# Dense node term of the first 48 chunks kept in SBUF, sharing its memory with the setup tensors

A Trainium2 kernel in raw Bass, reviewed for correctness before it was run.

## The reference

~~~python
import numpy as np
import jax
import jax.numpy as jnp
def _softmax(x, axis=-1):
    return jax.nn.softmax(x, axis=axis)
def _gelu(x):
    return jax.nn.gelu(x, approximate=True)
def _silu(x):
    return jax.nn.silu(x)
def _sigmoid(x):
    return jax.nn.sigmoid(x)
def _layernorm(x, axis=-1, eps=1e-05):
    m = jnp.mean(x, axis=axis, keepdims=True)
    v = jnp.var(x, axis=axis, keepdims=True)
    return (x - m) / jnp.sqrt(v + eps)
def _scatter_add(tgt, idx, src, axis=0):
    return tgt.at[idx].add(src)
def _segment_sum(src, seg, n):
    return jax.ops.segment_sum(src, seg, n)
kernel_name = 'mk_gnn_preln_d1_gnn_r64_70a215'
def setup_inputs(seed: int=0):
    np.random.seed(seed)
    _w = jnp.asarray
    def _rec_inputs():
        import jax
        import jax.numpy as jnp
        _gk = jax.random.key(seed)
        x = -0.000202 + 1 * jax.random.normal(jax.random.fold_in(_gk, 1), (100000, 64), jnp.float32)
        _s = jax.random.randint(jax.random.fold_in(_gk, 2), (25000,), 0, 100000, jnp.int32)
        _d = jax.random.randint(jax.random.fold_in(_gk, 3), (25000,), 0, 100000, jnp.int32)
        _loop = jnp.arange(100000, dtype=jnp.int32)
        src = jnp.concatenate([_s, _d, _loop])
        dst = jnp.concatenate([_d, _s, _loop])
        _o = jnp.argsort(dst, stable=True)
        src = src[_o]
        dst = dst[_o]
        return (x, src, dst)
    x, src, dst = _rec_inputs()
    def _L0_gnn_setup():
        import jax, jax.numpy as jnp
        import numpy as np
        N = 100000
        D = 64
        H = 128
        E = 25000
        key = jax.random.key(seed)
        k_nodes, k_edges, k_w1, k_w2 = jax.random.split(key, 4)
        nodes = jax.random.normal(k_nodes, (N, D), dtype=jnp.float32)
        edges = jax.random.randint(k_edges, (E, 2), 0, N, dtype=jnp.int32)
        W1 = jax.random.normal(k_w1, (2 * D, H), dtype=jnp.float32) * (1.0 / np.sqrt(2 * D))
        b1 = jnp.zeros((H,), dtype=jnp.float32)
        W2 = jax.random.normal(k_w2, (H, D), dtype=jnp.float32) * (1.0 / np.sqrt(H))
        b2 = jnp.zeros((D,), dtype=jnp.float32)
        return {'nodes': nodes, 'edges': edges, 'W1': W1, 'b1': b1, 'W2': W2, 'b2': b2}
    _L0_gnn_all = _L0_gnn_setup()
    _L0_gnn_in = {k: v for k, v in _L0_gnn_all.items() if k in ('W1', 'b1', 'W2', 'b2')}
    del _L0_gnn_all
    return {'x': x, 'src': src, 'dst': dst, 'L0_gnn_W1': _L0_gnn_in['W1'], 'L0_gnn_b1': _L0_gnn_in['b1'], 'L0_gnn_W2': _L0_gnn_in['W2'], 'L0_gnn_b2': _L0_gnn_in['b2']}
def reference(x, src, dst, L0_gnn_W1, L0_gnn_b1, L0_gnn_W2, L0_gnn_b2):
    import jax
    import jax.numpy as jnp
    def _L0_gnn_ref(nodes, edges, W1, b1, W2, b2):
        import jax, jax.numpy as jnp
        import numpy as np
        N = 100000
        D = 64
        H = 128
        E = 25000
        i = edges[:, 0]
        j = edges[:, 1]
        h_i = nodes[i]
        h_j = nodes[j]
        def mlp(x):
            return jax.nn.relu(x @ W1 + b1) @ W2 + b2
        m_ij = mlp(jnp.concatenate([h_i, h_j], axis=-1))
        m_ji = mlp(jnp.concatenate([h_j, h_i], axis=-1))
        out = nodes + jax.ops.segment_sum(m_ij, i, num_segments=N) + jax.ops.segment_sum(m_ji, j, num_segments=N)
        return out
    edge_index_t = jnp.stack([src, dst], axis=1)
    h = jnp.maximum(_layernorm(x, axis=-1), 0.0)
    x = x + _L0_gnn_ref(h, edge_index_t, L0_gnn_W1, L0_gnn_b1, L0_gnn_W2, L0_gnn_b2)
    return x
_drawn_inputs = setup_inputs
def setup_inputs(seed=0):
    import zlib
    import numpy as np
    out = dict(_drawn_inputs(seed))
    spreads = {'L0_gnn_b1': (0.0, 0.1), 'L0_gnn_b2': (0.0, 0.1)}
    factors = {}
    for name, (base, spread) in spreads.items():
        noise = np.random.default_rng([zlib.crc32(name.encode()), seed]).standard_normal(out[name].shape)
        drawn = base * np.exp(spread * noise) if base else spread * noise
        out[name] = jnp.asarray(drawn.astype(out[name].dtype))
    for name, factor in factors.items():
        out[name] = (out[name] * factor).astype(out[name].dtype)
    return out
~~~

## The kernel before

This version passed the check below.

Parts that the change does not touch are left out, as marked.

~~~python
from contextlib import ExitStack
import concourse.bass as bass
from concourse import mybir
F32 = mybir.dt.float32
BF16 = mybir.dt.bfloat16
I32 = mybir.dt.int32
ALU = mybir.AluOpType
ACT = mybir.ActivationFunctionType
AX = mybir.AxisListType
P = 128
BANK = 512
ENDS = 2
TILES = 2
SLOTS = TILES * ENDS
PER_ROUND = 2
PARTS = 3
EPS = 1e-5
FAR = 1 << 23
def gnn_layer(
    nc: bass.Bass,
    x: bass.AP,
    src: bass.AP,
    dst: bass.AP,
    W1: bass.AP,
    b1: bass.AP,
    W2: bass.AP,
    b2: bass.AP,
    out: bass.AP,
):
    N, D = x.shape
    E = src.shape[0]
    H = W1.shape[1]
    assert H == P and 2 * D == P
    ROUND = PER_ROUND * TILES
    COLS = -(-E // P)
    COLS += -COLS % ROUND
    LAST = E - (P - 1) * COLS
    assert 1 < LAST <= COLS
    BITS = COLS.bit_length()
    assert N << BITS < 1 << 31
    BLOCKS = -(-(COLS + 4 * TILES) * ENDS // P)
    WIDE = BLOCKS * P // ENDS
    R = 8
    CHUNK = P * R
    NCH = -(-N // CHUNK)
    NCH += NCH % 2
    OVER = NCH * CHUNK - N
    assert 0 <= OVER <= CHUNK
    LEAST = NCH + 2
    AHEAD = 2 * PER_ROUND
    MOST = COLS // ROUND
    assert LEAST < MOST
    SPREAD = 2 * ROUND
    TAIL = LEAST * ROUND - SPREAD
    TAIL_W = WIDE - TAIL
    TAIL_BLOCK = TAIL * ENDS // P
    assert (TAIL + SPREAD) * ENDS <= (TAIL_BLOCK + 1) * P and P * TAIL_W < 1 << 24
    FILL = 25
    NF = N // (P * FILL)
    REST = N - NF * P * FILL
    REST_P = 32
    REST_R = REST // REST_P
    assert REST_P * REST_R == REST and REST_R <= FILL
    FC = 2
    FB = 3
    STEPS = (NCH - FC) // FC
    assert STEPS % FB == 0 and NCH % FC == 0
    acc = nc.dram_tensor("accumulator", [N + ENDS * P, D], F32).ap()
    dense = nc.dram_tensor("dense", [NCH * CHUNK, D], F32).ap()
    tile_rows = nc.dram_tensor("tile_rows", [WIDE * ENDS, P], F32).ap()
    tail_rows = nc.dram_tensor("tail_rows", [P * TAIL_W, ENDS], F32).ap()
    with ExitStack() as ctx:
        def sb(name, shape, dt=F32):
            return ctx.enter_context(nc.sbuf_tensor(name, shape, dt))
        def sem(name):
            return ctx.enter_context(nc.semaphore(name))
        ident = sb("ident", [P, P])
        ones = sb("ones", [P, P])
        before = sb("before", [P, P], BF16)
        spare = sb("spare", [P, SLOTS])
        column = sb("column", [P, COLS])
        eps = sb("eps", [P, 1])
        root_of = sb("root_of", [P, 1])
        w1 = sb("w1", [P, H])
        w1x = sb("w1x", [P, H])
        w1s = sb("w1s", [P, H])
        w2 = sb("w2", [P, D])
        b1c = sb("b1c", [P, 1])
        b2r = sb("b2r", [P, D])
        b2_part = sb("b2_part", [P, PARTS, D], BF16)
        b2_rest = sb("b2_rest", [P, D])
        b2_own = sb("b2_own", [P, D])
        b2s = sb("b2s", [P, SLOTS, D], BF16)
        ones_b = sb("ones_b", [P, P], BF16)
        s_raw = sb("s_raw", [P, COLS], I32)
        d_raw = sb("d_raw", [P, COLS], I32)
        d_next = sb("d_next", [P, COLS], I32)
        loop_e = sb("loop_e", [P, COLS])
        drop = sb("drop", [P, COLS])
        keep = sb("keep", [P, COLS])
        shift_i = sb("shift_i", [P, COLS], I32)
        packed = sb("packed", [P, 2, COLS], I32)
        moves = sb("moves", [P, COLS], I32)
        edges = sb("edges", [P, WIDE, ENDS])
        turned_list = sb("turned_list", [P, BLOCKS, P])
        counts = sb("counts", [P, 2])
        kept = sb("kept", [P, 1])
        flags = sb("flags", [P, 4])
        zeros = sb("zeros", [P, ENDS, D])
        b2_fill = sb("b2_fill", [P, FILL, D])
        rounds_f = sb("rounds_f", [1, 2])
        rounds_i = sb("rounds_i", [1, 2], I32)
        rank = sb("rank", [P, SPREAD])
        stay = sb("stay", [P, SPREAD])
        none = sb("none", [P, 1])
        tail_n = sb("tail_n", [P, P])
        upto = sb("upto", [P, P])
        tail_end = sb("tail_end", [P, P])
        ended = sb("ended", [P, SPREAD, P])
        ended_at = sb("ended_at", [P, SPREAD, P])
        whose = sb("whose", [P, SPREAD])
        its_first = sb("its_first", [P, SPREAD])
        row = sb("row", [P, SPREAD])
        row_is = sb("row_is", [P, SPREAD])
        fits = sb("fits", [P, 1])
        row_i = sb("row_i", [P, SPREAD], I32)
        g_idx = [sb(f"g_idx{u}", [P, SLOTS], I32) for u in range(2)]
        s_idx = [sb(f"s_idx{u}", [P, SLOTS], I32) for u in range(2)]
        rows = [sb(f"rows{u}", [P, SLOTS, D]) for u in range(2)]
        upd = [sb(f"upd{u}", [P, SLOTS, D]) for u in range(2)]
        ends = [sb(f"ends{u}", [P, SLOTS, P]) for u in range(2)]
        same = [sb(f"same{u}", [P, SLOTS, P], BF16) for u in range(2)]
# ... lines 133 to 157 left out
        n_hid = sb("n_hid", [P, 2, BANK])
        n_out = sb("n_out", [P, R, D])
        fs = [sb(f"fs{b}", [P, FC, R, D]) for b in range(FB)]
        fn = [sb(f"fn{b}", [P, FC, R, D]) for b in range(FB)]
        bank = [ctx.enter_context(nc.psum_tensor(f"bank{b}", [P, BANK], F32)) for b in range(8)]
        E_TURN, E_HID, E_MSG, E_UPD, N_TURN, N_HID, N_MSG = bank[0], bank[1], bank[2], bank[3], bank[4], bank[5:7], bank[7]
# ... lines 164 to 228 left out
        n_out_set = sem("n_out_set")
        n_stored = sem("n_stored")
        n_out_free = sem("n_out_free")
        f_in = [sem(f"f_in{b}") for b in range(FB)]
        f_stored = [sem(f"f_stored{b}") for b in range(FB)]
        f_out_set = sem("f_out_set")
        COUNTED = 7
        FILL_MADE = COUNTED + 5
        KEPT = FILL_MADE + 6
        B2_DONE = 6 + PARTS
        LISTED = KEPT + 3 + 4 * BITS + 7
        SETUP_DONE = LISTED + 4 + 1
        N_FILLS = NF + 1
        ALL_WEIGHTS = 16 * 6
        ALL_CONSTS = 9
        GROUPS = [list(range(b, min(b + 4, BLOCKS))) for b in range(0, BLOCKS, 4)]
        assert len(GROUPS) <= 6
        block = ctx.enter_context(nc.Block())
        def flat(a):
            return a.rearrange("p s d -> p (s d)")
        def each(a):
            return a.unsqueeze(2).to_broadcast([a.shape[0], a.shape[1], D])
        def columns(k, first):
            return flat(edges[:, bass.ds(k * ROUND + first, TILES), :])
        def by_tile(a):
            return a[:].rearrange("p (t e) q -> p t e q", e=ENDS)
        def by_tile_column(k, first):
            return edges[:, bass.ds(k * ROUND + first, TILES), :]
        def by_end(a, end):
            return a[:].rearrange("p (t e) -> p t e", e=ENDS)[:, :, end]
        def messages():
            return E_MSG[:, 0:SLOTS * D].rearrange("p (s d) -> p s d", s=SLOTS)
        def more_rounds(engine):
            engine.wait_ge(rounds_set, 1)
            return engine.value_load(rounds_i[0:1, 0:1], min_val=0, max_val=MOST - LEAST)
        @block.sync
        def _(sp):
            sp.wait_ge(padded, 3)
            for raw, first in ((s_raw, src), (d_raw, dst)):
                for lo, hi in ((0, 112), (112, P - 1)):
                    sp.dma_start(raw[lo:hi, :], first[lo * COLS:hi * COLS].rearrange("(p n) -> p n", n=COLS)
                                 ).then_inc(lists_in, 16)
                sp.dma_start(raw[P - 1:P, 0:LAST], first[(P - 1) * COLS:E][None, :]).then_inc(lists_in, 16)
            for lo, hi in ((0, 112), (112, P - 1)):
                sp.dma_start(d_next[lo:hi, :], dst[lo * COLS + 1:hi * COLS + 1].rearrange("(p n) -> p n", n=COLS)
                             ).then_inc(lists_in, 16)
            sp.dma_start(d_next[P - 1:P, 0:LAST - 1], dst[(P - 1) * COLS + 1:E][None, :]).then_inc(lists_in, 16)
            sp.wait_ge(setup, FILL_MADE)
            for c in range(NF):
                sp.dma_start(acc[c * P * FILL:(c + 1) * P * FILL, :].rearrange("(p r) d -> p r d", p=P),
                             b2_fill[:]).then_inc(filled, 16)
            sp.dma_start(acc[NF * P * FILL:N, :].rearrange("(p r) d -> p r d", p=REST_P),
                         b2_fill[0:REST_P, 0:REST_R]).then_inc(filled, 16)
            sp.wait_ge(setup, LISTED)
            sp.dma_start(tail_rows.rearrange("(p n) e -> p n e", p=P), edges[:, TAIL:, :]).then_inc(tail_stored, 16)
            def load_ends(u, first_row):
                sp.dma_start(flat(ends[u][:]),
                             tile_rows[bass.ds(first_row, SLOTS), :].rearrange("s q -> (s q)").partition_broadcast(P)
                             ).then_inc(ends_in[u], 16)
            def load_x(first):
                sp.dma_start(nx[:], x[bass.ds(first, CHUNK), :].rearrange("(p r) d -> p r d", p=P)).then_inc(n_in, 16)
            def sp_round(k, load, old):
                for u in range(2):
                    sp.wait_ge(same_set, k * 2 + (u + 1))
                    load_ends(u, k * (ROUND * ENDS) + (u + 2) * SLOTS)
                if old:
                    sp.wait_ge(n_out_set, k)
                    sp.dma_start(dense[bass.ds(k * CHUNK - CHUNK, CHUNK), :].rearrange("(p r) d -> p r d", p=P),
                                 n_out[:]).then_inc(n_stored, 16)
                if load:
                    sp.wait_ge(n_xh_set, k + 1)
                    load_x(k * CHUNK + (CHUNK - OVER))
                if old:
                    sp.wait_ge(n_stored, k * 16)
                    sp.sem_inc(n_out_free, 1)
            sp.sem_inc(n_out_free, 1)
            load_x(0)
            sp.wait_ge(list_stored, 16 * len(GROUPS))
            for u in range(2):
                load_ends(u, u * SLOTS)
            more = more_rounds(sp)
            sp_round(0, True, False)
            sp.wait_ge(list_stored, 16 * (len(GROUPS) + 1))
            with sp.Fori(1, NCH - 1) as k:
                sp_round(k, True, True)
            sp_round(NCH - 1, False, True)
            sp_round(NCH, False, True)
            with sp.Fori(NCH + 1, more + LEAST) as k:
                sp_round(k, False, False)
            sp.wait_ge(all_scattered, 1)
            def load_step(b, first):
                for to, whence, at in ((fs, acc, first), (fn, dense, first + OVER)):
                    sp.dma_start(to[b][:], whence[bass.ds(at, FC * CHUNK), :].rearrange("(c p r) d -> p c r d", p=P, c=FC)
                                 ).then_inc(f_in[b], 16)
            for c in range(FC):
                start = c * CHUNK - OVER if c else 0
                for to, whence, at in ((fs, acc, start), (fn, dense, c * CHUNK)):
                    sp.dma_start(to[0][:, c], whence[at:at + CHUNK, :].rearrange("(p r) d -> p r d", p=P)
                                 ).then_inc(f_in[0], 16)
            for t in range(1, FB):
                load_step(t, FC * t * CHUNK - OVER)
            with sp.Fori(1, STEPS // FB) as k:
                for b in range(FB):
                    sp.wait_ge(f_stored[b], k * 16 + (16 if b == 0 else 0))
                    load_step(b, k * (FC * FB * CHUNK) + (FC * b * CHUNK - OVER))
            sp.wait_ge(f_stored[0], 16 * (STEPS // FB + 1))
            load_step(0, FC * STEPS * CHUNK - OVER)
        @block.gpsimd
        def _(pool):
            nc.gpsimd.memset(zeros[:], 0.0).then_inc(zeroed, 1)
            nc.gpsimd.memset(ones[:], 1.0).then_inc(consts, 1)
            nc.gpsimd.memset(eps[:], EPS).then_inc(consts, 1)
            pool.wait_ge(consts, 1)
            nc.gpsimd.affine_select(out=ident[:], in_=ones[:], compare_op=ALU.is_equal, fill=0.0, base=0,
                                    pattern=[[-1, P]], channel_multiplier=1).then_inc(consts, 1)
            nc.gpsimd.affine_select(out=before[:], in_=ones[:], compare_op=ALU.is_gt, fill=0.0, base=0,
                                    pattern=[[-1, P]], channel_multiplier=1).then_inc(consts, 1)
            nc.gpsimd.iota(column[:], [[1, COLS]], base=0, channel_multiplier=0,
                           allow_small_or_imprecise_dtypes=True).then_inc(consts, 1)
            nc.gpsimd.iota(spare[:], [[0, TILES], [P, ENDS]], base=N, channel_multiplier=1,
                           allow_small_or_imprecise_dtypes=True).then_inc(consts, 1)
            nc.gpsimd.iota(rank[:], [[P, SPREAD]], base=0, channel_multiplier=1,
                           allow_small_or_imprecise_dtypes=True).then_inc(consts, 1)
            nc.gpsimd.iota(stay[:], [[1, SPREAD]], base=0, channel_multiplier=TAIL_W,
                           allow_small_or_imprecise_dtypes=True).then_inc(consts, 1)
            nc.gpsimd.iota(none[:], [[0, 1]], base=TAIL_W - 1, channel_multiplier=TAIL_W,
                           allow_small_or_imprecise_dtypes=True).then_inc(consts, 1)
            pool.wait_ge(zeroed, 1)
            for end in range(ENDS):
                pool.dma_start(acc[N + end * P:N + (end + 1) * P, :], zeros[:, end, :]).then_inc(added[end], 16)
            pool.sem_inc(scattered, 1)
            def gather(u, s):
                pool.indirect_dma_start(
                    out=rows[u][:, s, :], out_offset=None, in_=x[:, :],
                    in_offset=bass.IndirectOffsetOnAxis(ap=g_idx[u][:, s:s + 1], axis=0)).then_inc(gathered[u], 16)
            def scatter_tile(u, t, k):
                if t == 0:
# ... lines 366 to 369 left out
                for end in range(ENDS):
                    pool.wait_ge(added[end], done)
                pool.sem_inc(scattered if t == 0 else pool_steps, 1)
                for end in range(ENDS):
                    s = ENDS * t + end
                    pool.indirect_dma_start(
                        out=acc[:, :], out_offset=bass.IndirectOffsetOnAxis(ap=s_idx[u][:, s:s + 1], axis=0),
                        in_=upd[u][:, s, :], in_offset=None, compute_op=ALU.add).then_inc(added[end], 16)
            more = more_rounds(pool)
            for i in range(AHEAD):
# ... lines 380 to 384 left out
                if i == 1:
# ... lines 386 to 389 left out
                    for c in range(SPREAD):
                        pool.indirect_dma_start(
                            out=edges[:, TAIL + c, :], out_offset=None, in_=tail_rows[:, :],
                            in_offset=bass.IndirectOffsetOnAxis(ap=row_i[:, c:c + 1], axis=0)).then_inc(tail_in, 16)
            pool.wait_ge(filled, 16 * N_FILLS)
            def pool_pair(u, k, load=True):
                if load:
                    pool.wait_ge(g_idx_set, k * 2 + (u + AHEAD + 1))
# ... lines 398 to 414 left out
        def _(act):
# ... lines 416 to 444 left out
            def sum_pair(v, m):
                act.wait_ge(scattered, m)
                act.wait_ge(e_upd_made, m)
                nc.scalar.copy(flat(upd[v][:]), E_UPD[:, 0:SLOTS * D]).then_inc(e_upd_set, 1)
            def act_slot(u, k, new, first=False):
                n, m = k * 2 + (u + 1), k * 2 + (u + 2)
                square_pair(m)
# ... lines 452 to 493 left out
            sum_pair(1, more * PER_ROUND + LEAST * PER_ROUND)
            def store_step(b, first, count):
                act.wait_ge(f_out_set, count)
                act.dma_start(out[bass.ds(first, FC * CHUNK), :].rearrange("(c p r) d -> p c r d", p=P, c=FC),
                              fs[b][:]).then_inc(f_stored[b], 16)
            act.wait_ge(f_out_set, 1)
            act.dma_start(out[0:CHUNK, :].rearrange("(p r) d -> p r d", p=P), fs[0][:, 0]).then_inc(f_stored[0], 16)
            act.wait_ge(f_stored[0], 16)
            act.dma_start(out[CHUNK - OVER:2 * CHUNK - OVER, :].rearrange("(p r) d -> p r d", p=P), fs[0][:, 1]
                          ).then_inc(f_stored[0], 16)
            for t in range(1, FB):
                store_step(t, FC * t * CHUNK - OVER, t + 1)
# ... lines 506 to 509 left out
            for b in range(FB):
                act.wait_ge(f_stored[b], 16 * (STEPS // FB + (2 if b == 0 else 0)))
        @block.vector
        def _(dve):
            count = [0]
            def step(ins):
                count[0] += 1
                ins.then_inc(setup, 1)
                dve.wait_ge(setup, count[0])
            nc.vector.memset(s_raw[:], -1).then_inc(padded, 1)
            nc.vector.memset(d_raw[:], -1).then_inc(padded, 1)
            nc.vector.memset(d_next[:], FAR).then_inc(padded, 1)
            dve.wait_ge(lists_in, 16 * 9)
            step(nc.vector.tensor_tensor(loop_e[:], s_raw[:], d_raw[:], ALU.is_equal))
# ... lines 524 to 553 left out
            for b in range(BITS):
                old, new, far = packed[:, b % 2], packed[:, (b + 1) % 2], 1 << b
                step(nc.vector.tensor_scalar(moves[:], old, 31 - b, 31, ALU.logical_shift_left,
                                             ALU.arith_shift_right))
                step(nc.vector.scalar_tensor_tensor(out=new, in0=moves[:], scalar=-1, in1=old,
                                                    op0=ALU.bitwise_xor, op1=ALU.bitwise_and))
                step(nc.vector.copy_predicated(new[:, 0:COLS - far], moves[:, far:], old[:, far:]))
                step(nc.vector.copy_predicated(d_raw[:, 0:COLS - far], moves[:, far:], d_raw[:, far:]))
            step(nc.vector.tensor_scalar(shift_i[:], packed[:, BITS % 2], BITS, None, ALU.arith_shift_right))
            step(nc.vector.tensor_copy(edges[:, 0:COLS, 0], shift_i[:]))
            step(nc.vector.tensor_copy(edges[:, 0:COLS, 1], d_raw[:]))
            step(nc.vector.tensor_copy(flat(edges[:, COLS:, :]), spare[:, 0:1].to_broadcast([P, (WIDE - COLS) * ENDS])))
            step(nc.vector.tensor_scalar(moves[:], column[:], kept[:, 0:1], None, ALU.is_ge))
            for e in range(ENDS):
                step(nc.vector.copy_predicated(edges[:, 0:COLS, e], moves[:], spare[:, 0:1].to_broadcast([P, COLS])))
            assert count[0] == LISTED
            tail_count = [0]
            def tail_step(ins):
# ... lines 572 to 575 left out
            tail_step(nc.vector.tensor_copy(tail_end[:], bank[5][:, 0:P]))
            tail_step(nc.vector.tensor_scalar(fits[:], tail_end[:, P - 1:P], float(SPREAD * P), None, ALU.is_le))
            dve.wait_ge(sums, 2)
            step(nc.vector.tensor_reduce(rounds_f[:, 0:1], bank[6][0:1, 0:P], AX.X, ALU.max))
            step(nc.vector.tensor_scalar(rounds_f[:, 1:2], rounds_f[:, 0:1], float(ROUND - 1 - LEAST * ROUND), 0.0,
                                         ALU.add, ALU.max))
            step(nc.vector.tensor_scalar(rounds_f[:, 0:1], fits[0:1, :], -1.0, 1.0, ALU.mult, ALU.add))
            step(nc.vector.tensor_tensor(rounds_i[:, 1:2], rounds_f[:, 1:2], rounds_f[:, 0:1], ALU.mult))
            nc.vector.tensor_scalar(rounds_i[:, 0:1], rounds_i[:, 1:2], ROUND.bit_length() - 1, None,
                                    ALU.arith_shift_right).then_inc(rounds_set, 1)
            step(nc.vector.tensor_tensor(w1s[:], w1[:], w1x[:], ALU.add))
            assert count[0] == SETUP_DONE
            def prepare(u, cols):
                nc.vector.tensor_scalar(g_idx[u][:], cols, float(N - 1), None, ALU.min).then_inc(g_idx_set, 1)
            def centre_pair(u, m, between=None):
                nc.vector.tensor_reduce(e_sum[:], rows[u][:], AX.X, ALU.add).then_inc(e_summed, 1)
                if between:
                    between()
                dve.wait_ge(e_summed, m)
                nc.vector.scalar_tensor_tensor(out=e_cen[:], in0=each(e_sum[:]), scalar=-1.0 / D, in1=rows[u][:],
                                               op0=ALU.mult, op1=ALU.add).then_inc(e_centred, 1)
            def var_pair(m):
                dve.wait_ge(e_squared, m)
                nc.vector.tensor_reduce(e_var[:], e_sq[:], AX.X, ALU.add).then_inc(e_var_set, 1)
            def node_pair(m):
                dve.wait_ge(e_std_set, m)
                nc.vector.reciprocal(e_inv[:], e_std[:]).then_inc(e_inv_set, 1)
                dve.wait_ge(e_inv_set, m)
                nc.vector.scalar_tensor_tensor(out=e_h[:], in0=e_cen[:], scalar=0.0, in1=each(e_inv[:]),
                                               op0=ALU.max, op1=ALU.mult).then_inc(e_h_set, 1)
            def aim_pair(v, m):
                dve.wait_ge(goal_set, m)
                dve.wait_ge(scattered, m)
                nc.vector.tensor_copy(s_idx[v][:], goal[v][:]).then_inc(s_idx_set, 1)
            def dve_slot(u, k, new, old, first=False):
                n, m = k * 2 + (u + 1), k * 2 + (u + 2)
                dve.wait_ge(ends_in[u], k * 16 + 16)
                nc.vector.tensor_tensor(seen[u][:, :, 2], by_tile(ends[u])[:, :, 0],
                                        by_tile_column(k, u * TILES)[:, :, 1].unsqueeze(2).to_broadcast([P, TILES, P]),
                                        ALU.is_equal).then_inc(seen_set, 1)
                nc.vector.tensor_tensor(same[u][:], ends[u][:],
                                        columns(k, u * TILES).unsqueeze(2).to_broadcast([P, SLOTS, P]),
                                        ALU.is_equal).then_inc(same_set, 1)
                dve.wait_ge(gathered[1 - u], k * (16 * SLOTS) + 16 * SLOTS * (u + 1))
                def ahead():
                    dve.wait_ge(same_set, n)
                    nc.vector.tensor_tensor(seen[u][:, :, 0:2], by_tile(same[u]),
                                            before[:].unsqueeze(1).unsqueeze(1).to_broadcast([P, TILES, ENDS, P]),
                                            ALU.mult).then_inc(seen_set, 1)
                centre_pair(1 - u, m, between=ahead)
                prepare(1 - u, columns(k, (u + 3) * TILES))
                dve.wait_ge(seen_set, k * 4 + (2 * u + 2))
                nc.vector.tensor_reduce(by_end(dup, 1), seen[u][:, :, 1:3].rearrange("p t c q -> p t (c q)"), AX.X,
                                        ALU.add).then_inc(dup_set, 1)
                var_pair(m)
                nc.vector.tensor_reduce(by_end(dup, 0), seen[u][:, :, 0], AX.X, ALU.add).then_inc(dup_set, 1)
                dve.wait_ge(e_turned, n)
                node_pair(m)
                if not first:
                    aim_pair(1 - u, k * 2 + u)
                if new and u == 0:
                    dve.wait_ge(n_in, k * 16 + 16)
                    nc.vector.tensor_reduce(n_sum[:], nx[:], AX.X, ALU.add).then_inc(n_summed, 1)
                dve.wait_ge(dup_set, k * 4 + (2 * u + 2))
                nc.vector.scalar_tensor_tensor(out=away[:], in0=dup[:], scalar=0.0, in1=spare[:],
                                               op0=ALU.is_gt, op1=ALU.mult).then_inc(away_set, 1)
                if new and u == 0:
                    dve.wait_ge(n_summed, k + 1)
                    nc.vector.scalar_tensor_tensor(out=n_cen[:], in0=each(n_sum[:]), scalar=-1.0 / D, in1=nx[:],
                                                   op0=ALU.mult, op1=ALU.add).then_inc(n_centred, 1)
                if old and u == 1:
                    dve.wait_ge(n_msg_made, k)
                    dve.wait_ge(n_out_free, k)
                    nc.vector.scalar_tensor_tensor(out=n_out[:], in0=N_MSG[:].rearrange("p (r d) -> p r d", r=R),
                                                   scalar=flags[:, 2:3], in1=n_xh[:], op0=ALU.mult,
                                                   op1=ALU.add).then_inc(n_out_set, 1)
                if new and u == 0:
                    dve.wait_ge(n_squared, k + 1)
                    nc.vector.tensor_reduce(n_var[:], n_sq[:], AX.X, ALU.add).then_inc(n_var_set, 1)
                dve.wait_ge(e_msg_made, n)
                dve.wait_ge(e_part_set, k * 4 + (2 * u + 1))
                nc.vector.tensor_tensor(e_rest[:], messages(), e_part[:, 0], ALU.subtract).then_inc(e_rest_set, 1)
                if new and u == 0:
                    dve.wait_ge(n_std_set, k + 1)
                    nc.vector.reciprocal(n_inv[:], n_std[:]).then_inc(n_inv_set, 1)
                    dve.wait_ge(n_inv_set, k + 1)
                    nc.vector.scalar_tensor_tensor(out=n_h[:], in0=n_cen[:], scalar=0.0, in1=each(n_inv[:]),
                                                   op0=ALU.max, op1=ALU.mult).then_inc(n_h_set, 1)
                if new and u == 1:
                    dve.wait_ge(n_h_set, k + 1)
                    if old:
                        dve.wait_ge(n_out_set, k)
                    nc.vector.tensor_tensor(n_xh[:], nx[:], n_h[:], ALU.add).then_inc(n_xh_set, 1)
                dve.wait_ge(e_rest_set, n)
                dve.wait_ge(e_part_set, k * 4 + (2 * u + 2))
                nc.vector.tensor_tensor(e_part[:, 2], e_rest[:], e_part[:, 1], ALU.subtract).then_inc(e_split_set, 1)
                dve.wait_ge(away_set, n)
                nc.vector.tensor_tensor(goal[u][:], columns(k, u * TILES), away[:], ALU.max).then_inc(goal_set, 1)
            def deal_tail():
                tail_step(nc.vector.tensor_tensor(ended[:], tail_end[:].unsqueeze(1).to_broadcast([P, SPREAD, P]),
                                                  rank[:].unsqueeze(2).to_broadcast([P, SPREAD, P]), ALU.is_le))
                tail_step(nc.vector.tensor_reduce(whose[:], ended[:], AX.X, ALU.add))
                tail_step(nc.vector.tensor_tensor(ended_at[:], tail_end[:].unsqueeze(1).to_broadcast([P, SPREAD, P]),
                                                  ended[:], ALU.mult))
                tail_step(nc.vector.tensor_reduce(its_first[:], ended_at[:], AX.X, ALU.max))
                tail_step(nc.vector.scalar_tensor_tensor(out=row[:], in0=whose[:], scalar=float(TAIL_W), in1=rank[:],
                                                         op0=ALU.mult, op1=ALU.add))
                tail_step(nc.vector.tensor_tensor(row[:], row[:], its_first[:], ALU.subtract))
                tail_step(nc.vector.tensor_scalar(row_is[:], rank[:], tail_end[:, P - 1:P], None, ALU.is_lt))
                tail_step(nc.vector.scalar_tensor_tensor(out=row[:], in0=row[:], scalar=none[:], in1=row_is[:],
                                                         op0=ALU.subtract, op1=ALU.mult))
                tail_step(nc.vector.tensor_scalar(row[:], row[:], none[:], None, ALU.add))
                tail_step(nc.vector.tensor_tensor(row[:], row[:], stay[:], ALU.subtract))
                tail_step(nc.vector.scalar_tensor_tensor(out=row[:], in0=row[:], scalar=fits[:], in1=stay[:],
                                                         op0=ALU.mult, op1=ALU.add))
                nc.vector.tensor_copy(row_i[:], row[:]).then_inc(tail_idx_set, 1)
            def part_b2():
# ... lines 693 to 703 left out
                for part in range(1, PARTS):
                    b2_step(nc.vector.scalar_tensor_tensor(out=b2_own[:], in0=b2_part[:, part],
                                                           scalar=ident[:, part:part + 1], in1=b2_own[:],
                                                           op0=ALU.mult, op1=ALU.add))
                b2_step(nc.vector.tensor_copy(b2s[:], b2_own[:].unsqueeze(1).to_broadcast([P, SLOTS, D])))
                assert done[0] == B2_DONE
            more = more_rounds(dve)
            for i in range(3):
                if i == 2:
                    deal_tail()
                    part_b2()
                    dve.wait_ge(gathered[0], 16 * SLOTS)
                    centre_pair(0, 1)
                prepare(i % 2, flat(edges[:, i * TILES:(i + 1) * TILES, :]))
            var_pair(1)
            node_pair(1)
            for u in range(2):
                dve_slot(u, 0, True, False, first=(u == 0))
            dve.wait_ge(tail_in, 16 * SPREAD)
            with dve.Fori(1, NCH) as k:
                for u in range(2):
                    dve_slot(u, k, True, True)
            for u in range(2):
                dve_slot(u, NCH, False, True)
            with dve.Fori(NCH + 1, more + LEAST) as k:
                for u in range(2):
                    dve_slot(u, k, False, False)
            aim_pair(1, more * PER_ROUND + LEAST * PER_ROUND)
            def sum_step(b, landed):
                dve.wait_ge(f_in[b], landed)
                nc.vector.tensor_tensor(fs[b][:], fs[b][:], fn[b][:], ALU.add).then_inc(f_out_set, 1)
            for t in range(FB):
                sum_step(t, 64 if t == 0 else 32)
            with dve.Fori(1, STEPS // FB) as k:
                for b in range(FB):
                    sum_step(b, k * 32 + (64 if b == 0 else 32))
            sum_step(0, 32 * (STEPS // FB) + 64)
        @block.tensor
        def _(pe):
            pe.wait_ge(consts, ALL_CONSTS)
            pe.wait_ge(setup, COUNTED)
            nc.tensor.matmul(bank[7][:, 0:2], ones[:], counts[:], start=True, stop=True).then_inc(sums, 1)
            pe.wait_ge(setup, KEPT)
            nc.tensor.transpose(bank[6][0:1, 0:P], kept[:], ident[:]).then_inc(sums, 1)
            nc.tensor.matmul(bank[5][:, 0:P], tail_n[:], upto[:], start=True, stop=True).then_inc(tail_summed, 1)
            pe.wait_ge(setup, LISTED)
            for n, group in enumerate(GROUPS):
                for b in group:
                    last = nc.tensor.transpose(bank[n][:, (b % 4) * P:(b % 4 + 1) * P],
# ... lines 753 to 768 left out
            def hidden_chunk(k):
                pe.wait_ge(n_hT_set, k + 1)
                for half in range(2):
                    part = slice(half * D, half * D + D)
                    nc.tensor.matmul(N_HID[half][:], w1s[part, :], n_hT[part, :], start=True, stop=True
                                     ).then_inc(n_hid_made, 1)
            def message_chunk(k, half):
                pe.wait_ge(n_hid_set, k * 2 + (half - 1))
                for r in range(R // 2):
                    o = (2 * r + half) * D
                    last = nc.tensor.matmul(N_MSG[:, o:o + D], n_hid[:, half, r * P:(r + 1) * P], w2[:],
                                            start=True, stop=True)
                if half == 1:
                    last.then_inc(n_msg_made, 1)
            def sum_pair(v, n):
# ... lines 784 to 786 left out
                for t in range(TILES):
                    src_s, dst_s = ENDS * t, ENDS * t + 1
                    for s, terms in ((src_s, ((same[v][:, src_s, :], src_s), (seen[v][:, t, 2, :], dst_s))),
                                     (dst_s, ((same[v][:, dst_s, :], dst_s),))):
                        for i, (shares, whose) in enumerate(terms):
                            for part in range(PARTS):
                                last = nc.tensor.matmul(E_UPD[:, s * D:(s + 1) * D], shares, e_part[:, part, whose, :],
                                                        start=(i == 0 and part == 0),
                                                        stop=(i == len(terms) - 1 and part == PARTS - 1))
                last.then_inc(e_upd_made, 1)
            def pe_slot(u, k, new, old, first=False):
                n, m = k * 2 + (u + 1), k * 2 + (u + 2)
                pe.wait_ge(e_hT_set, n)
# ... lines 800 to 826 left out
            for u in range(2):
                pe_slot(u, 0, True, False, first=(u == 0))
            pe.wait_ge(tail_in, 16 * SPREAD)
            pe.wait_ge(e_hT_set, PER_ROUND + 1)
            nc.tensor.transpose(E_TURN[:, TILES * P:(TILES + 1) * P],
# ... lines 832 to 843 left out
_INS = ["x", "src", "dst", "L0_gnn_W1", "L0_gnn_b1", "L0_gnn_W2", "L0_gnn_b2"]
def kernel(**inputs):
# ... lines 846 to 851 left out
    for name in _INS:
        a = _np.ascontiguousarray(inputs[name])
        arrays[f"in_{name}_dram"] = a
        args.append(nc.dram_tensor(f"in_{name}_dram", a.shape, _mybir.dt.from_np(a.dtype), kind="ExternalInput").ap())
    out = nc.dram_tensor("out_dram", arrays["in_x_dram"].shape, _mybir.dt.float32, kind="ExternalOutput").ap()
# ... lines 857 to 860 left out
~~~

## The change

The dense part of the layer's output used to go to a DRAM tensor chunk by chunk and come back for the final sum. This version keeps the first 48 of 98 chunks in one SBUF tensor, `held`, and sends only the other 50 through `dense`. To make room, tensors needed only during setup (`column`, the raw lists, `packed`, `moves`, `b2_fill`, `ended` and others) become views of `held`. The node rounds and the final sum are each split into a held part and a stored part, with the semaphore targets adjusted.

~~~diff
--- before.py
+++ after.py
@@ -45,8 +45,9 @@
     NCH = -(-N // CHUNK)
     NCH += NCH % 2
     OVER = NCH * CHUNK - N
     assert 0 <= OVER <= CHUNK
+    HELD = 48
     LEAST = NCH + 2
     AHEAD = 2 * PER_ROUND
     MOST = COLS // ROUND
     assert LEAST < MOST
@@ -63,23 +64,32 @@
     assert REST_P * REST_R == REST and REST_R <= FILL
     FC = 2
     FB = 3
     STEPS = (NCH - FC) // FC
-    assert STEPS % FB == 0 and NCH % FC == 0
+    assert STEPS % FB == 0 and NCH % FC == 0 and HELD % (FC * FB) == 0 and HELD < NCH
+    HELD_TURNS = HELD // (FC * FB)
     acc = nc.dram_tensor("accumulator", [N + ENDS * P, D], F32).ap()
-    dense = nc.dram_tensor("dense", [NCH * CHUNK, D], F32).ap()
+    dense = nc.dram_tensor("dense", [(NCH - HELD) * CHUNK, D], F32).ap()
     tile_rows = nc.dram_tensor("tile_rows", [WIDE * ENDS, P], F32).ap()
     tail_rows = nc.dram_tensor("tail_rows", [P * TAIL_W, ENDS], F32).ap()
     with ExitStack() as ctx:
         def sb(name, shape, dt=F32):
             return ctx.enter_context(nc.sbuf_tensor(name, shape, dt))
         def sem(name):
             return ctx.enter_context(nc.semaphore(name))
+        held = sb("held", [P, HELD * R * D])
+        taken = [0]
+        def early(columns, dt=F32):
+            first = taken[0]
+            taken[0] += columns
+            assert taken[0] <= HELD * R * D
+            piece = held[:, first:first + columns]
+            return piece if dt == F32 else piece.bitcast(dt)
         ident = sb("ident", [P, P])
         ones = sb("ones", [P, P])
         before = sb("before", [P, P], BF16)
         spare = sb("spare", [P, SLOTS])
-        column = sb("column", [P, COLS])
+        column = early(COLS)
         eps = sb("eps", [P, 1])
         root_of = sb("root_of", [P, 1])
         w1 = sb("w1", [P, H])
         w1x = sb("w1x", [P, H])
@@ -91,34 +101,34 @@
         b2_rest = sb("b2_rest", [P, D])
         b2_own = sb("b2_own", [P, D])
         b2s = sb("b2s", [P, SLOTS, D], BF16)
         ones_b = sb("ones_b", [P, P], BF16)
-        s_raw = sb("s_raw", [P, COLS], I32)
-        d_raw = sb("d_raw", [P, COLS], I32)
-        d_next = sb("d_next", [P, COLS], I32)
-        loop_e = sb("loop_e", [P, COLS])
-        drop = sb("drop", [P, COLS])
-        keep = sb("keep", [P, COLS])
-        shift_i = sb("shift_i", [P, COLS], I32)
-        packed = sb("packed", [P, 2, COLS], I32)
-        moves = sb("moves", [P, COLS], I32)
+        s_raw = early(COLS, I32)
+        d_raw = early(COLS, I32)
+        d_next = early(COLS, I32)
+        loop_e = early(COLS)
+        drop = early(COLS)
+        keep = early(COLS)
+        shift_i = early(COLS, I32)
+        packed = early(2 * COLS, I32).rearrange("p (b n) -> p b n", b=2)
+        moves = early(COLS, I32)
         edges = sb("edges", [P, WIDE, ENDS])
         turned_list = sb("turned_list", [P, BLOCKS, P])
         counts = sb("counts", [P, 2])
         kept = sb("kept", [P, 1])
         flags = sb("flags", [P, 4])
         zeros = sb("zeros", [P, ENDS, D])
-        b2_fill = sb("b2_fill", [P, FILL, D])
+        b2_fill = early(FILL * D).rearrange("p (r d) -> p r d", d=D)
         rounds_f = sb("rounds_f", [1, 2])
         rounds_i = sb("rounds_i", [1, 2], I32)
         rank = sb("rank", [P, SPREAD])
         stay = sb("stay", [P, SPREAD])
         none = sb("none", [P, 1])
         tail_n = sb("tail_n", [P, P])
         upto = sb("upto", [P, P])
         tail_end = sb("tail_end", [P, P])
-        ended = sb("ended", [P, SPREAD, P])
-        ended_at = sb("ended_at", [P, SPREAD, P])
+        ended = early(SPREAD * P).rearrange("p (c q) -> p c q", q=P)
+        ended_at = early(SPREAD * P).rearrange("p (c q) -> p c q", q=P)
         whose = sb("whose", [P, SPREAD])
         its_first = sb("its_first", [P, SPREAD])
         row = sb("row", [P, SPREAD])
         row_is = sb("row_is", [P, SPREAD])
@@ -255,8 +265,10 @@
         def by_tile_column(k, first):
             return edges[:, bass.ds(k * ROUND + first, TILES), :]
         def by_end(a, end):
             return a[:].rearrange("p (t e) -> p t e", e=ENDS)[:, :, end]
+        def held_chunks(first, chunks):
+            return held[:].rearrange("p (c r d) -> p c r d", r=R, d=D)[:, bass.ds(first, chunks)]
         def messages():
             return E_MSG[:, 0:SLOTS * D].rearrange("p (s d) -> p s d", s=SLOTS)
         def more_rounds(engine):
             engine.wait_ge(rounds_set, 1)
@@ -286,21 +298,21 @@
                              tile_rows[bass.ds(first_row, SLOTS), :].rearrange("s q -> (s q)").partition_broadcast(P)
                              ).then_inc(ends_in[u], 16)
             def load_x(first):
                 sp.dma_start(nx[:], x[bass.ds(first, CHUNK), :].rearrange("(p r) d -> p r d", p=P)).then_inc(n_in, 16)
-            def sp_round(k, load, old):
+            def sp_round(k, load, store):
                 for u in range(2):
                     sp.wait_ge(same_set, k * 2 + (u + 1))
                     load_ends(u, k * (ROUND * ENDS) + (u + 2) * SLOTS)
-                if old:
+                if store:
                     sp.wait_ge(n_out_set, k)
-                    sp.dma_start(dense[bass.ds(k * CHUNK - CHUNK, CHUNK), :].rearrange("(p r) d -> p r d", p=P),
+                    sp.dma_start(dense[bass.ds(k * CHUNK - (HELD + 1) * CHUNK, CHUNK), :].rearrange("(p r) d -> p r d", p=P),
                                  n_out[:]).then_inc(n_stored, 16)
                 if load:
                     sp.wait_ge(n_xh_set, k + 1)
                     load_x(k * CHUNK + (CHUNK - OVER))
-                if old:
-                    sp.wait_ge(n_stored, k * 16)
+                if store:
+                    sp.wait_ge(n_stored, k * 16 - HELD * 16)
                     sp.sem_inc(n_out_free, 1)
             sp.sem_inc(n_out_free, 1)
             load_x(0)
             sp.wait_ge(list_stored, 16 * len(GROUPS))
@@ -308,32 +320,37 @@
                 load_ends(u, u * SLOTS)
             more = more_rounds(sp)
             sp_round(0, True, False)
             sp.wait_ge(list_stored, 16 * (len(GROUPS) + 1))
-            with sp.Fori(1, NCH - 1) as k:
+            with sp.Fori(1, HELD + 1) as k:
+                sp_round(k, True, False)
+            with sp.Fori(HELD + 1, NCH - 1) as k:
                 sp_round(k, True, True)
             sp_round(NCH - 1, False, True)
             sp_round(NCH, False, True)
             with sp.Fori(NCH + 1, more + LEAST) as k:
                 sp_round(k, False, False)
             sp.wait_ge(all_scattered, 1)
-            def load_step(b, first):
-                for to, whence, at in ((fs, acc, first), (fn, dense, first + OVER)):
+            def load_step(b, first, stored):
+                places = [(fs, acc, first)]
+                if stored:
+                    places.append((fn, dense, first + (OVER - HELD * CHUNK)))
+                for to, whence, at in places:
                     sp.dma_start(to[b][:], whence[bass.ds(at, FC * CHUNK), :].rearrange("(c p r) d -> p c r d", p=P, c=FC)
                                  ).then_inc(f_in[b], 16)
             for c in range(FC):
                 start = c * CHUNK - OVER if c else 0
-                for to, whence, at in ((fs, acc, start), (fn, dense, c * CHUNK)):
-                    sp.dma_start(to[0][:, c], whence[at:at + CHUNK, :].rearrange("(p r) d -> p r d", p=P)
-                                 ).then_inc(f_in[0], 16)
+                sp.dma_start(fs[0][:, c], acc[start:start + CHUNK, :].rearrange("(p r) d -> p r d", p=P)
+                             ).then_inc(f_in[0], 16)
             for t in range(1, FB):
-                load_step(t, FC * t * CHUNK - OVER)
-            with sp.Fori(1, STEPS // FB) as k:
-                for b in range(FB):
-                    sp.wait_ge(f_stored[b], k * 16 + (16 if b == 0 else 0))
-                    load_step(b, k * (FC * FB * CHUNK) + (FC * b * CHUNK - OVER))
+                load_step(t, FC * t * CHUNK - OVER, False)
+            for first_turn, last_turn, stored in ((1, HELD_TURNS, False), (HELD_TURNS, STEPS // FB, True)):
+                with sp.Fori(first_turn, last_turn) as k:
+                    for b in range(FB):
+                        sp.wait_ge(f_stored[b], k * 16 + (16 if b == 0 else 0))
+                        load_step(b, k * (FC * FB * CHUNK) + (FC * b * CHUNK - OVER), stored)
             sp.wait_ge(f_stored[0], 16 * (STEPS // FB + 1))
-            load_step(0, FC * STEPS * CHUNK - OVER)
+            load_step(0, FC * STEPS * CHUNK - OVER, True)
         @block.gpsimd
         def _(pool):
             nc.gpsimd.memset(zeros[:], 0.0).then_inc(zeroed, 1)
             nc.gpsimd.memset(ones[:], 1.0).then_inc(consts, 1)
@@ -606,9 +623,9 @@
             def aim_pair(v, m):
                 dve.wait_ge(goal_set, m)
                 dve.wait_ge(scattered, m)
                 nc.vector.tensor_copy(s_idx[v][:], goal[v][:]).then_inc(s_idx_set, 1)
-            def dve_slot(u, k, new, old, first=False):
+            def dve_slot(u, k, new, old, first=False, hold=False):
                 n, m = k * 2 + (u + 1), k * 2 + (u + 2)
                 dve.wait_ge(ends_in[u], k * 16 + 16)
                 nc.vector.tensor_tensor(seen[u][:, :, 2], by_tile(ends[u])[:, :, 0],
                                         by_tile_column(k, u * TILES)[:, :, 1].unsqueeze(2).to_broadcast([P, TILES, P]),
@@ -644,10 +661,14 @@
                     nc.vector.scalar_tensor_tensor(out=n_cen[:], in0=each(n_sum[:]), scalar=-1.0 / D, in1=nx[:],
                                                    op0=ALU.mult, op1=ALU.add).then_inc(n_centred, 1)
                 if old and u == 1:
                     dve.wait_ge(n_msg_made, k)
-                    dve.wait_ge(n_out_free, k)
-                    nc.vector.scalar_tensor_tensor(out=n_out[:], in0=N_MSG[:].rearrange("p (r d) -> p r d", r=R),
+                    if hold:
+                        to = held_chunks(k - 1, 1)[:, 0]
+                    else:
+                        dve.wait_ge(n_out_free, k - HELD)
+                        to = n_out[:]
+                    nc.vector.scalar_tensor_tensor(out=to, in0=N_MSG[:].rearrange("p (r d) -> p r d", r=R),
                                                    scalar=flags[:, 2:3], in1=n_xh[:], op0=ALU.mult,
                                                    op1=ALU.add).then_inc(n_out_set, 1)
                 if new and u == 0:
                     dve.wait_ge(n_squared, k + 1)
@@ -719,26 +740,33 @@
             node_pair(1)
             for u in range(2):
                 dve_slot(u, 0, True, False, first=(u == 0))
             dve.wait_ge(tail_in, 16 * SPREAD)
-            with dve.Fori(1, NCH) as k:
+            dve.wait_ge(filled, 16 * N_FILLS)
+            with dve.Fori(1, HELD + 1) as k:
+                for u in range(2):
+                    dve_slot(u, k, True, True, hold=True)
+            with dve.Fori(HELD + 1, NCH) as k:
                 for u in range(2):
                     dve_slot(u, k, True, True)
             for u in range(2):
                 dve_slot(u, NCH, False, True)
             with dve.Fori(NCH + 1, more + LEAST) as k:
                 for u in range(2):
                     dve_slot(u, k, False, False)
             aim_pair(1, more * PER_ROUND + LEAST * PER_ROUND)
-            def sum_step(b, landed):
+            def sum_step(b, landed, more_of_it):
                 dve.wait_ge(f_in[b], landed)
-                nc.vector.tensor_tensor(fs[b][:], fs[b][:], fn[b][:], ALU.add).then_inc(f_out_set, 1)
+                nc.vector.tensor_tensor(fs[b][:], fs[b][:], more_of_it, ALU.add).then_inc(f_out_set, 1)
             for t in range(FB):
-                sum_step(t, 64 if t == 0 else 32)
-            with dve.Fori(1, STEPS // FB) as k:
+                sum_step(t, 32 if t == 0 else 16, held_chunks(t * FC, FC))
+            with dve.Fori(1, HELD_TURNS) as k:
                 for b in range(FB):
-                    sum_step(b, k * 32 + (64 if b == 0 else 32))
-            sum_step(0, 32 * (STEPS // FB) + 64)
+                    sum_step(b, k * 16 + (32 if b == 0 else 16), held_chunks(k * (FC * FB) + b * FC, FC))
+            with dve.Fori(HELD_TURNS, STEPS // FB) as k:
+                for b in range(FB):
+                    sum_step(b, k * 32 + ((48 if b == 0 else 32) - 16 * HELD_TURNS), fn[b][:])
+            sum_step(0, 32 * (STEPS // FB) + (48 - 16 * HELD_TURNS), fn[0][:])
         @block.tensor
         def _(pe):
             pe.wait_ge(consts, ALL_CONSTS)
             pe.wait_ge(setup, COUNTED)
~~~

## The check

The check is the build for the chip, then a run in the instruction-level simulator with its race detector on. The run must end, and the outputs must be finite and agree with the reference within bounds. The ways it can end:

A. it passes
B. a data race: two accesses to the same memory (SBUF, PSUM or DRAM) that nothing orders, a PSUM bank conflict among them
C. a semaphore race: a wait that different increments can meet, or an increment or clear that is not ordered with a wait and can change what the wait sees
D. deadlock or hang: instructions wait on each other for ever, whether the build finds the cycle, the simulator stops, or the run times out
E. NaN or inf turns up in an output or on the way
F. wrong values: finite, but they differ from the reference by more than the check allows
G. a read of memory that was never written or still holds another tile's data, or an access out of bounds
H. the build refuses the kernel: no space, an operand or instruction that the hardware rules do not allow, or a check of the builder such as low-precision accumulation
I. the chip stops the program with an error

## The review, before the run

The sizes are N = 100000, COLS = 1172, NCH = 98, OVER = 352, STEPS = 48, FB = 3 and HELD_TURNS = 8.

**Setup views against held writes.** This is the riskiest area. `early` hands out 11·1172 + 1600 + 2·1024 = 16540 of 24576 columns, so chunks 0 to 32 of `held` lie on setup data. The first held write is in vector round 1 at u = 1, so every user of the views must be finished by then.
- The raw lists are written by memsets and nine DMAs, and the vector engine waits on `lists_in` 16·9. Their visible later uses, and those of `packed`, `moves` and `shift_i`, are vector instructions under `step`, which waits after each one.
- `column` is written by Pool and read in setup under `step`, so its write is already ordered with the vector engine.
- `ended` and `ended_at` are used only in `deal_tail`, before round 0, under `tail_step`.
- `b2_fill` is read by 32 sync-queue DMAs that may still be running. The new `dve.wait_ge(filled, 16 * N_FILLS)` stands before the held loop and covers all 512 increments. Those DMAs need only `FILL_MADE`, so the wait closes no cycle.
- The views do not overlap one another. Concurrent accesses to separate columns of one tensor already occurred with `edges`.

**Held writes and reads.** `held_chunks(k - 1, 1)` with k = 1..48 writes chunks 0..47 in full. Each write raises `n_out_set`, and the same slot later runs `dve.wait_ge(n_out_set, k)`, so the write is complete long before the final sum. The final reads start at 6k + 2b and end at chunk 47. No unwritten byte is read.

**n_out and dense.**
- Rounds 49..98 write dense offsets 0..49 chunks, which matches the new size of 50.
- The vector engine needs `n_out_free >= k - HELD`, which runs from 1 to 50. The sync engine supplies one at the start and one after each of rounds 49..97, so 50 are there for round 98.
- `n_stored` targets run from 16 to 800, one store per target.
- `n_out_set` still rises once per round from 1 to 98, so waiters in the unshown code see the same counts.
- Dropping the `n_out_set` wait from sync rounds 1..48 exposes nothing. `load_x` still waits for `n_xh_set >= k + 1`, which follows the round's `n_out_set` in vector order.

**Final sum counts.**
- f_in[0]: 32 at first, then 16 per turn to 144 at k = 7. Turn 8 adds 32 to give 176, and the wait is 256 + 48 − 128 = 176. At k = 15 both are 400, and the closing step has 432 on both sides.
- f_in[1] and f_in[2]: 16, then 128 at k = 7, then 160 at k = 8. The wait is 256 + 32 − 128 = 160.
- Each reload waits for `f_stored[b]`, so loads of two turns never share a semaphore in flight. The same wait protects `fn` from turn 9 on.
- `dense` is read at `first + (OVER - HELD*CHUNK)`, which is row 0 at k = 8 and row 49152 in the closing step. The latter ends exactly at 51200.
- `dense` is read after the 800 wait, and `acc` after `all_scattered`.
- `f_out_set` still receives 49 increments, so the scalar engine's stores are unaffected.

**Layout and numerics.** A held chunk has n_out's `[P, R, D]` layout, and the two operands of the sum have matching `[P, 2, 8, 64]` shapes. Chunk 0 pairs with acc row 0 and chunk 1 with row 672, as before. The arithmetic is the same fp32 sum.

**Build.** `held` takes 96 KiB per partition and frees about 65 KiB. Estimating the unshown tensors at 24 KB, the total is about 186 KiB. The Trainium skill's page "SBUF — State Buffer" gives about 208 KiB usable on trn2. The int32 views are same-width bitcasts, and their slices and rearranges have the old shapes.

**Least trusted place.** The aliasing deserves the least trust, because another engine might read a setup view in the lines left out. The `setup` increments shown come only from the vector engine's `step`, and nothing visible suggests such a reader.

Chances: A 86, B 5, C 1, D 2, E 1, F 1, G 1, H 3, I 0.
Forecast: A

## The result

The version passed the check.

## Which parts matter

Each of these was run through the same check:

- the change without its part at lines 648 to 740 (from `dve.wait_ge(n_out_free, k)`) of the kernel before: deadlocked ("DeadlockException: Deadlock detected! / simulate(): machine quiescent with 9 timeline(s) still parked — deadlock: /   core 0 I-1438: parked on SemWait { wait: SyncWait { sync_type: semaphore, id: 170, ant_name: Some("n_out_free"), wait_mode: sem_ge_reg, wait_value: None, wait_reg: Some("DVE_DVE___fori_1295_i_snap_1298") }, receive_overhead_ns: 7 }")

## Why

**The `n_out_free` handshake decides most, and a run stops on it.** That run also takes out the rest of the vector engine's part at lines 648 to 740, the wait on `filled` and the new sum counts among it, but the tool names `n_out_free`. The sync engine gives one increment before `load_x(0)`. After that it gives one only in rounds that run `sp_round` with `store` true, from round HELD + 1 = 49 on. The vector engine asks for `dve.wait_ge(n_out_free, k - HELD)` only when `hold` is false, so it needs 1 to 50 in rounds 49 to 98. The sync engine supplies 50 by the end of round 97.

The run without the vector engine's part restores `dve.wait_ge(n_out_free, k)` in every round from 1. Round 1 passes on the initial increment, and round 2 needs 2.
- The waiter is that wait, in the u = 1 slot of round 2. It stands before the same slot's write of `n_xh`, which raises `n_xh_set` to 3.
- The holder is the sync engine's `sp.sem_inc(n_out_free, 1)` of round 49. It stands after round 2's `sp.wait_ge(n_xh_set, k + 1)`, which asks for 3.

Each needs the other to go first. The tool names `n_out_free` with `sem_ge_reg`, which fits a wait inside a `Fori` loop. The trip is counted from the code, not printed.

**Setup tensors under `held`.** `early` hands out 16540 columns and a chunk takes 512, so chunks 0 to 32 cover them. Apart from Pool's write of `column` and the memsets and DMAs that fill the raw lists, the visible uses of the views other than `b2_fill` are vector instructions under `step` and `tail_step`, which come before round 0. `b2_fill` is at columns 12892 to 14491, in chunks 25 to 28, so the first held write to touch it is in round 26.

`dve.wait_ge(filled, 16 * N_FILLS)` waits for all 512 increments before any held write. It may not be the only order. Pool waits for `filled` before `pool_pair` is defined and used, and the vector engine asks for `scattered >= 2` in round 1 through `aim_pair`. If the second increment comes from a scatter after Pool's wait, the order already exists. The lines calling `scatter_tile` are left out, and the new wait removed alone was not run.

**Held values.** `held_chunks(k - 1, 1)[:, 0]` fills chunks 0 to 47 in rounds 1 to 48. The same slot then runs `dve.wait_ge(n_out_set, k)`, so each write is complete before the final sum reads it. Writing `k` for `k - 1` would leave chunk 0 with setup data, sum shifted chunks, and in round 48 write past the end of `held`, which has chunks 0 to 47 (not run).

**Rows of `dense`.** Stores go to `k * CHUNK - (HELD + 1) * CHUNK`, which is row 0 in round 49 and row 50176 in round 98. Reads start at row 0 in turn 8 and end at row 51200, the tensor's size. Leaving `HELD * CHUNK` out of one side would take that side's stores or reads past the end of the tensor (not run).

**Counts of the final sum.** `f_in[0]` holds 144 after turn 7 and 176 after turn 8. The wait in turn 8 is 256 + 48 − 128 = 176. Keeping the old offset of 64 without the correction would ask for 320 in that turn, which the loads issued by then do not supply (not run).

The full version passed, so the build found room for `held` and the race detector found no fault in these orders. The evidence does not settle which of the other new lines are each necessary.

## On a chip

No chip run is shown, so the pass leaves open how the kernel behaves and how fast it is on a chip. The code waits for full totals on `filled` and `f_in`, which the Trainium skill's page "DMA: Bandwidth & Descriptors" requires before data counts as landed.

## The review in hindsight

The review forecast A and was right. The step that decided it was counting `n_out_free` on both sides: "runs from 1 to 50", with the sync engine giving one at the start and one after each of rounds 49 to 97. The run without the vector engine's part deadlocked on exactly that semaphore. The counts of `f_in` and the end row of `dense` also hold when worked again.

One point could be sharper. The review treats the wait on `filled` as the guard of `b2_fill` for the first held write. By its own layout, `b2_fill` lies in chunks 25 to 28, so round 26 is the first to touch it, and Pool's earlier wait on `filled` may already order the two through `scattered`. This does not change the forecast.

## What to carry to other kernels

When some trips of a producer stop using a handshake, subtract those trips on both sides, and check that each wait's target is reached by increments that do not themselves depend on that wait. The run with only one side changed deadlocked, since the wait asked for increments that later trips alone would give. When setup tensors share memory with a later buffer, find which trip first overwrites each one, check that every earlier access to it is ordered before that trip, and count every increment of the DMAs that still read it.
